# A change to a kernel

A Trainium2 kernel in Tile for eight cores. Each change is traced through the code before it is run; then its result is given, and at the end why.

## The inputs

From the reference program:

~~~python
kernel_name = 'mk_macaron_d1_jaxref_r8_a09fb3'
_drawn_inputs = setup_float32
def setup_float32(seed: int=0):
    np.random.seed(seed)
    _w = jnp.asarray
    def _L0_attn_setup():
        import jax, jax.numpy as jnp
        import numpy as np
        HIDDEN = 256
        HEADS = 16
        HEAD_DIM = HIDDEN // HEADS
        NEG = -10000000000.0
        key = jax.random.key(0)
        k1, k2, k3 = jax.random.split(key, 3)
        x = jax.random.normal(k1, (2, 256, HIDDEN), dtype=jnp.float32)
        w_qkv = jax.random.normal(k2, (HIDDEN, 3 * HIDDEN), dtype=jnp.float32) / np.sqrt(HIDDEN)
        w_out = jax.random.normal(k3, (HIDDEN, HIDDEN), dtype=jnp.float32) / np.sqrt(HIDDEN)
        return {'x': x, 'w_qkv': w_qkv, 'w_out': w_out}
    _L0_attn_in = _L0_attn_setup()
    def _L0_ffn_setup():
        import jax, jax.numpy as jnp
        import numpy as np
        B, S, H, E, I, TOPK = (1, 128, 256, 16, 128, 2)
        SCALE = 1.0
        key = jax.random.key(0)
        k0, k1, k2, k3 = jax.random.split(key, 4)
        hidden_states = jax.random.normal(k0, (B, S, H), dtype=jnp.float32)
        gate_w = jax.random.normal(k1, (E, H), dtype=jnp.float32) * 0.02
        gate_up_proj = jax.random.normal(k2, (E, H, 2 * I), dtype=jnp.float32) / np.sqrt(H)
        down_proj = jax.random.normal(k3, (E, I, H), dtype=jnp.float32) / np.sqrt(I)
        return {'hidden_states': hidden_states, 'gate_w': gate_w, 'gate_up_proj': gate_up_proj, 'down_proj': down_proj}
    _L0_ffn_in = _L0_ffn_setup()
    _d = {'L0_attn_x': _L0_attn_in['x'], 'L0_attn_w_qkv': _L0_attn_in['w_qkv'], 'L0_attn_w_out': _L0_attn_in['w_out'], 'L0_ffn_gate_w': _L0_ffn_in['gate_w'], 'L0_ffn_gate_up_proj': _L0_ffn_in['gate_up_proj'], 'L0_ffn_down_proj': _L0_ffn_in['down_proj']}
    _x0 = _d['L0_attn_x']
    _d['L0_attn_x'] = jax.random.normal(jax.random.fold_in(jax.random.key(0), 1), (16, 256, 256), dtype=_x0.dtype)
    del _x0
    return _d
def setup_float32(seed=0):
    import zlib
    import numpy as np
    out = dict(_drawn_inputs(seed))
    spreads = {}
    factors = {}
    for name, (base, spread) in spreads.items():
        noise = np.random.default_rng([zlib.crc32(name.encode()), seed]).standard_normal(out[name].shape)
        drawn = base * np.exp(spread * noise) if base else spread * noise
        out[name] = jnp.asarray(drawn.astype(out[name].dtype))
    for name, factor in factors.items():
        out[name] = (out[name] * factor).astype(out[name].dtype)
    return out
def setup_inputs():
    return {k: jnp.asarray(v).astype(jnp.bfloat16) for k, v in setup_float32(0).items()}
~~~

## The kernel

This version passes the check below.

~~~python
import numpy as np
import ml_dtypes
import concourse.bass as bass
from concourse import mybir
from concourse.bass import MemoryType
from concourse.libnrt import PhysicalAddress, get_dma_mask_from_physical, logical_to_physical_core_id
BF = mybir.dt.bfloat16
F32 = mybir.dt.float32
U16 = mybir.dt.uint16
ALU = mybir.AluOpType
ACT = mybir.ActivationFunctionType
P = 128
EPS = 1e-5
LO = 1e-20
NW0 = 16
HI = 1e30
ENG = (mybir.EngineType.PE, mybir.EngineType.Activation, mybir.EngineType.DVE)
def input_shard_spec():
    return {"L0_attn_x": (("core_a", "core_b", "hbm"), None, None)}
def _consts():
    c = np.zeros((P, 128 + 32 + 128 + 128 + 128), np.float32)
    c[:, 0:128] = np.eye(P)
    for t in range(P):
        c[t, 128 + (127 - t) // 4] = 16.0 ** ((127 - t) % 4)
    c[:, 160:288] = 1.0
    blk = (np.arange(P) // 32) % 2
    c[:, 288:416] = (blk == 0)[None, :]
    c[:, 416:544] = (blk == 1)[None, :]
    m = np.zeros((P, 2), np.float32)
    m[:, 0] = (np.arange(P) // 16) % 2 == 0
    m[:, 1] = (np.arange(P) // 16) % 2 == 1
    return c.astype(ml_dtypes.bfloat16), m
def kernel(tc, ins, outs):
    nc = tc.nc
    x_d = ins["L0_attn_x"]
    wqkv_d = ins["L0_attn_w_qkv"]
    wout_d = ins["L0_attn_w_out"]
    gw_d = ins["L0_ffn_gate_w"]
    gup_d = ins["L0_ffn_gate_up_proj"]
    dn_d = ins["L0_ffn_down_proj"]
    out_d = outs[0]
    cb, cm = _consts()
    cb_d = nc.inline_tensor(cb, name="kconst_bf")
    cm_d = nc.inline_tensor(cm, name="kconst_f32")
    from contextlib import ExitStack
    with ExitStack() as es:
        W = es.enter_context(tc.tile_pool(name="w", bufs=1))
        A = es.enter_context(tc.tile_pool(name="act", bufs=1))
        T = es.enter_context(tc.tile_pool(name="tmp", bufs=2))
        PS = es.enter_context(tc.tile_pool(name="ps", bufs=2, space=MemoryType.PSUM))
        block = es.enter_context(ExitStack())
        block.enter_context(tc.block(schedule_with_timeline_sim=True))
        cur = [0]
        def tmp(shape, dt, name):
            return T.tile(shape, dt, name=f"{name}_{cur[0]}")
        def ps(shape, dt, name):
            return PS.tile(shape, dt, name=name, tag=f"ps{cur[0]}")
        wmb = [PS.tile([P, 512], F32, name="wm", tag="sc", bufs=4)]
        def warm(src, n):
            w = src.shape[1]
            with tc.high_priority(offset=-4000):
                for _ in range(n):
                    nc.tensor.matmul(wmb[0][:, 0:w], src[:, 0:128], src, start=True, stop=True)
        x0 = A.tile([P, 4, 256], BF, name="x0")
        xv = x_d.rearrange("s (tt p) h -> p (s tt) h", p=P)
        nc.sync.dma_start(out=x0[:, 0:2, :], in_=xv[:, 0:2, :])
        cst = W.tile([P, 544], BF, name="cst")
        nc.scalar.dma_start(out=cst[:], in_=cb_d[:, :])
        gwn = W.tile([16, 256], BF, name="gwn")
        nc.scalar.dma_start(out=gwn[:], in_=gw_d[:, :])
        nc.sync.dma_start(out=x0[:, 2:4, :], in_=xv[:, 2:4, :])
        msk = W.tile([P, 2], F32, name="msk")
        nc.scalar.dma_start(out=msk[:], in_=cm_d[:, :])
        gv = gup_d.rearrange("(a b) (g q) n -> a g b (q n)", a=4, g=32)
        wgh = [W.tile([P, 4, 1024], BF, name=f"wg{h}") for h in range(2)]
        for h in range(2):
            for a in range(4):
                nc.sync.dma_start(out=wgh[h][32 * a : 32 * a + 32], in_=gv[a, :, :, 1024 * h : 1024 * h + 1024])
        wg = [wgh[q // 4][:, :, (q % 4) * 256 : (q % 4 + 1) * 256] for q in range(8)]
        wdt = W.tile([P, 4, 1024], BF, name="wd")
        dv = dn_d.rearrange("(a b) (g q) n -> a g b (q n)", a=4, g=32)
        for a in range(4):
            nc.sync.dma_start(out=wdt[32 * a : 32 * a + 32], in_=dv[a])
        wd = [wdt[:, :, q * 256 : (q + 1) * 256] for q in range(4)]
        wqkv = W.tile([P, 2, 768], BF, name="wqkv")
        nc.sync.dma_start(out=wqkv[:], in_=wqkv_d.rearrange("(c p) n -> p c n", p=P))
        wout = W.tile([P, 2, 256], BF, name="wout")
        nc.sync.dma_start(out=wout[:], in_=wout_d.rearrange("(c p) n -> p c n", p=P))
        wz = W.tile([P, 256], BF, name="wz")
        nc.vector.memset(wz[:].bitcast(F32), 0.0)
        warm(wz[:], NW0)
        ident = cst[:, 0:128]
        msel = cst[:, 128:160]
        ones = cst[:, 160:288]
        selk = [cst[:, 288:416], cst[:, 416:544]]
        cmask = W.tile([P, 2, 256], F32, name="cmask")
        nc.gpsimd.memset(cmask[:], 0.0)
        nc.gpsimd.affine_select(
            out=cmask[:], in_=cmask[:], pattern=[[128, 2], [-1, 256]], compare_op=ALU.is_ge,
            fill=-1e30, base=0, channel_multiplier=1,
        )
        idf = W.tile([P, P], F32, name="idf")
        tri = W.tile([P, 2, 128], BF, name="tri")
        nc.gpsimd.memset(tri[:], 1.0)
        nc.gpsimd.affine_select(
            out=tri[:], in_=tri[:], pattern=[[0, 2], [1, 128]], compare_op=ALU.is_ge,
            fill=0.0, base=0, channel_multiplier=-1,
        )
        mhalf = W.tile([P, 4], F32, name="mhalf")
        nc.gpsimd.memset(mhalf[:], -0.5)
        mone = W.tile([P, 1], F32, name="mone")
        nc.gpsimd.memset(mone[:], -1.0)
        nc.gpsimd.tensor_copy(idf[:], ident)
        xz = [[[A.tile([P, 2, 128], BF, name=f"xz{s}_{t}_{j}") for j in range(4)] for t in range(2)] for s in range(2)]
        iz = [[[A.tile([P, 2, 128], BF, name=f"iz{s}_{t}_{h}") for h in range(2)] for t in range(2)] for s in range(2)]
        va = [A.tile([P, 2, 16, 17], BF, name=f"va{s}") for s in range(2)]
        def zero(eng, t):
            eng.memset(t[:].rearrange("p a b -> p (a b)").bitcast(F32), 0.0)
        for s in range(2):
            for t in range(2):
                for j in range(4):
                    zero(nc.gpsimd if s or t else nc.vector, xz[s][t][j])
        for s in range(2):
            for t in range(2):
                for h in range(2):
                    zero(nc.gpsimd, iz[s][t][h])
            nc.gpsimd.memset(va[s][:, :, :, 16:17], 1.0)
        cur[0] = 1
        gT_ps = ps([P, 2, 16], BF, "gT_ps")
        for c in range(2):
            nc.tensor.transpose(gT_ps[:, c, :], gwn[:, c * 128 : (c + 1) * 128], ident[0:16, 0:16])
        g1 = W.tile([P, 2, 16], BF, name="g1")
        nc.vector.tensor_copy(g1[:], gT_ps[:])
        gm_ps = ps([P, 16], F32, "gm_ps")
        for c in range(2):
            nc.tensor.matmul(gm_ps[:], ones, g1[:, c, :], start=(c == 0), stop=(c == 1))
        gsum = W.tile([P, 16], F32, name="gsum")
        nc.vector.tensor_scalar(gsum[:], gm_ps[:], -1.0, None, op0=ALU.mult)
        g1f = W.tile([P, 2, 16], F32, name="g1f")
        nc.gpsimd.tensor_copy(g1f[:], g1[:])
        def after(inst, prev):
            tc.add_manual_dep(
                inst.ins, prev.ins.name,
                mybir.DependencyInfo(mybir.DependencyClass.NoSync, mybir.DependencyReason.DATA),
                reason="one accumulation group open per PSUM bank",
            )
        def stats(x, mv):
            st = tmp([P, 6], F32, name="st")
            nc.vector.bn_stats(st[:], x)
            nc.vector.bn_aggr(mv, st[:])
        def rstd(mv, n, name):
            rs = tmp([P, n], F32, name=name)
            nc.gpsimd.tensor_scalar(rs[:], mv, EPS, 1.0, op0=ALU.add, op1=ALU.mult)
            nc.gpsimd.tensor_tensor(rs[:], rs[:], mhalf[:, 0:n], op=ALU.pow)
            return rs
        def transposes(tp, src, idn):
            for tt in range(len(src)):
                for c in range(2):
                    r = nc.tensor.transpose(
                        tp[:, c, tt * 128 : (tt + 1) * 128], src[tt][:, c * 128 : (c + 1) * 128], idn
                    )
            return r
        last_gu = [None]
        def ffn(s, x, raw, half_outer, done):
            tags, hr, cw, gu = [None] * 2, [None] * 2, [None] * 2, [None] * 2
            z, i_z = xz[s], iz[s]
            def prepare(tt):
                pre = ps([P, 512], F32, f"pre{tt}")
                tp = pre[:, 384:512].bitcast(BF).rearrange("p (c t) -> p c t", c=2)
                bank = PS.tile([P, 512], F32, name="rt", tag="sc", bufs=4)
                if raw:
                    xr_ps = bank[:, 0:128].bitcast(BF).rearrange("p (c t) -> p c t", c=2)
                else:
                    xr_ps = pre[:, 0:256].rearrange("p (c t) -> p c t", c=2)
                lg = bank[:, 384:400]
                tg = bank[:, 400:496]
                xdt = BF if raw else F32
                transposes(xr_ps, [x[tt]], ident if raw else idf[:])
                xr = tmp([P, 2, 128], xdt, name="xr" if raw else "xrf")
                nc.scalar.copy(xr[:], xr_ps)
                if raw:
                    warm(xr[:].rearrange("p a b -> p (a b)"), 3)
                mv = tmp([P, 2], F32, name="mv")
                xc = tmp([P, 256], BF, name="xc")
                stats(x[tt], mv[:])
                nc.vector.tensor_scalar(
                    xc[:].rearrange("p (q g) -> p q g", q=8), x[tt].rearrange("p (g q) -> p q g", q=8),
                    mv[:, 0:1], None, op0=ALU.subtract,
                )
                if raw or s == 0:
                    warm(xc[:], 3)
                transposes(tp, [xc[:]], ident)
                for j in range(4):
                    sl = slice(32 * j, 32 * j + 32)
                    zz = z[tt][j][sl]
                    if tt == 0:
                        nc.vector.tensor_copy(zz, tp[sl])
                    else:
                        nc.scalar.copy(zz, tp[sl])
                mm = [(c, (g1 if raw else g1f)[:, c, :]) for c in range(2)]
                for n, (c, g) in enumerate(mm):
                    nc.tensor.matmul(lg, xr[:, c, :], g, start=(n == 0), stop=(n == len(mm) - 1))
                mx = tmp([P, 8], F32, name="mx")
                ix = tmp([P, 8], U16, name="ix")
                ls = tmp([P, 16], F32, name="ls")
                nc.vector.scalar_tensor_tensor(ls[:], gsum[:], mv[:, 0:1], lg, op0=ALU.mult, op1=ALU.add)
                nc.vector.max(mx[:], ls[:])
                nc.vector.max_index(ix[:], mx[:], ls[:])
                tr = tmp([P, 2, 32], BF, name="tr")
                nc.vector.tensor_tensor(
                    tr[:], ix[:, 0:2].unsqueeze(2).to_broadcast([P, 2, 32]),
                    msel.unsqueeze(1).to_broadcast([P, 2, 32]), op=ALU.mult,
                )
                nc.tensor.matmul(tg[:, 0:64], ones, tr[:].rearrange("p b c -> p (b c)"), start=True, stop=True)
                for k in range(2):
                    nc.tensor.matmul(tg[:, 64:96], selk[k], tr[:, k, :], start=(k == 0), stop=(k == 1))
                tags[tt] = tmp([P, 96], U16, name="tags")
                nc.vector.tensor_copy(tags[tt][:], tg)
                if raw or s == 0:
                    warm(z[tt][0][:, 0, :], 5)
                rs = rstd(mv[:, 1:2], 1, "rsf")
                hr[tt] = tmp([P, 1], F32, name="hr")
                r2 = tmp([P, 1], F32, name="r2")
                nc.gpsimd.tensor_scalar(hr[tt][:], rs[:], 0.5, 1.0, op0=ALU.mult, op1=ALU.mult)
                nc.gpsimd.tensor_tensor(r2[:], hr[tt][:], hr[tt][:], op=ALU.mult)
                nrs = tmp([P, 1], F32, name="nrs")
                nc.gpsimd.tensor_scalar(nrs[:], rs[:], -1.0, 1.0, op0=ALU.mult, op1=ALU.mult)
                p = tmp([P, 2], F32, name="p")
                nc.scalar.activation(p[:], mx[:, 0:2], ACT.Exp, scale=nrs[:])
                nc.gpsimd.tensor_scalar(p[:], p[:], 1.0, 1.6e38, op0=ALU.add, op1=ALU.min)
                cs = tmp([P, 1], F32, name="cs")
                nc.gpsimd.tensor_tensor(cs[:], p[:, 0:1], p[:, 1:2], op=ALU.add)
                nc.gpsimd.tensor_tensor(cs[:], cs[:], mone[:], op=ALU.pow)
                cw[tt] = tmp([P, 2], F32, name="cw")
                nc.gpsimd.tensor_scalar(cw[tt][:], p[:], cs[:], r2[:], op0=ALU.mult, op1=ALU.mult)
            def split(tt):
                return s == 1 and tt == 1
            def part(tt, k):
                return gu[tt][k] if split(tt) else gu[tt][:, k, :]
            def gate_up(tt, k, qs):
                for q in qs:
                    r = nc.tensor.matmul_sparse(
                        part(tt, k), z[tt][q % 4][:, q // 4, :],
                        tags[tt][:, k * 32 : (k + 1) * 32], wg[q],
                        start=(q == 0 and (k == 0 or split(tt))), stop=(q == 7 and (k == 1 or split(tt))),
                    )
                    if raw and s == 1 and q == 0:
                        after(r, last_gu[0])
                last_gu[0] = r
            def expert_mid(tt):
                inter = tmp([P, 4, 2, 32], BF, name="inter")
                th = tmp([P, 2, 128], F32, name="th")
                for k in range(2) if split(tt) else [None]:
                    t, g = (th[:], gu[tt][:, :, 0:128]) if k is None else (th[:, k, :], gu[tt][k][:, 0:128])
                    nc.scalar.activation(t, g, ACT.Tanh, scale=hr[tt][:])
                    nc.vector.scalar_tensor_tensor(t, t, 1.0, g, op0=ALU.add, op1=ALU.mult)
                for k in range(2):
                    nc.vector.scalar_tensor_tensor(
                        inter[:, :, k, :], th[:, k, :].rearrange("p (g q) -> p q g", q=4),
                        cw[tt][:, 1 - k : 2 - k], part(tt, k)[:, 128:256].rearrange("p (g q) -> p q g", q=4),
                        op0=ALU.mult, op1=ALU.mult,
                    )
                if raw or s == 0:
                    warm(inter[:].rearrange("p a b c -> p (a b c)"), 3)
                return inter
            def down(tt, inter):
                iy = ps([P, 512], F32, "iy")
                itp = iy[:, 0:128].bitcast(BF).rearrange("p (a b) -> p a b", a=2)
                y = iy[:, 256:512]
                for qq in range(2):
                    nc.tensor.transpose(
                        itp[:, qq, :], inter[:, 2 * qq : 2 * qq + 2, :, :].rearrange("p a b c -> p (a b c)"), ident
                    )
                cp = nc.scalar.copy if tt == 0 or (s == 1 and not raw) else nc.vector.tensor_copy
                cp(i_z[tt][0][0:64], itp[0:64])
                cp(i_z[tt][1][64:128], itp[64:128])
                for q in range(4):
                    nc.tensor.matmul_sparse(
                        y, i_z[tt][q % 2][:, q // 2, :], tags[tt][:, 64:96], wd[q],
                        start=(q == 0), stop=(q == 3),
                    )
                done(tt, y)
            for tt in range(2):
                prepare(tt)
            yield
            for tt in range(2):
                gu[tt] = ps([P, 2, 256], F32, f"gu{tt}")
                if split(tt):
                    other = PS.tile([P, 512], F32, name="gu1k", tag="sc", bufs=4)
                    gu[tt] = (gu[tt][:, 0, :], other[:, 0:256])
            for qs in [range(0, 4), range(4, 8)] if half_outer else [range(8)]:
                for tt in range(2):
                    for k in range(2):
                        gate_up(tt, k, qs)
            yield
            mid = [expert_mid(tt) for tt in range(2)]
            for tt in range(2):
                down(tt, mid[tt])
            yield
        def attn_in(s, x):
            mv = tmp([P, 2, 2], F32, name="mva")
            xn = tmp([P, 2, 256], BF, name="xn")
            for tt in range(2):
                stats(x[:, tt, :], mv[:, tt, :])
            rs = [rstd(mv[:, tt, 1:2], 1, "rs") for tt in range(2)]
            for tt in range(2):
                nc.vector.tensor_scalar(
                    xn[:, tt, :], x[:, tt, :], mv[:, tt, 0:1], rs[tt][:],
                    op0=ALU.subtract, op1=ALU.mult,
                )
            tp = ps([P, 2, 256], BF, "xT")
            transposes(tp, [xn[:, 0, :], xn[:, 1, :]], ident)
            xt = tmp([P, 2, 256], BF, name="xt")
            (nc.scalar.copy if s == 0 else nc.vector.tensor_copy)(xt[:], tp[:])
            yield
            qT = tmp([P, 2, 2, 256], BF, name="qT")
            kT = tmp([P, 2, 256], BF, name="kT")
            for m in range(2):
                qk = ps([P, 2, 256], F32, "qk")
                for n, off in enumerate((256, 0)):
                    for c in range(2):
                        nc.tensor.matmul(
                            qk[:, n, :], wqkv[:, c, off + m * 128 : off + (m + 1) * 128], xt[:, c, :],
                            start=(c == 0), stop=(c == 1),
                        )
                nc.scalar.copy(kT[:, m, :], qk[:, 0, :])
                nc.vector.tensor_scalar(qT[:, 0, m, :], qk[:, 1, :], msk[:, 0:1], None, op0=ALU.mult)
                nc.scalar.activation(qT[:, 1, m, :], qk[:, 1, :], ACT.Copy, scale=msk[:, 1:2])
            def values():
                pv = ps([P, 2, 256], F32, "pv")
                for tt in range(2):
                    for c in range(2):
                        nc.tensor.matmul(
                            pv[:, tt, :], xt[:, c, tt * 128 : (tt + 1) * 128], wqkv[:, c, 512:768],
                            start=(c == 0), stop=(c == 1),
                        )
                nc.vector.tensor_copy(
                    va[s][:, :, :, 0:16], pv[:].rearrange("p t (h d) -> p t h d", h=16)
                )
            yield qT, kT, values
        def attn(s, x, qT, kT, values):
            heads = [(m, b, a) for m in range(2) for b in range(2) for a in range(4)]
            scores = [None] * 16
            pt = [tmp([P, 384], BF, name=f"pt{i}") for i in range(16)]
            for i, (m, b, a) in enumerate(heads):
                sc = PS.tile([P, 512], F32, name="sc", tag="sc", bufs=4)
                sl = slice(32 * a, 32 * a + 32)
                nc.tensor.matmul(
                    sc[:, 0:256], kT[sl, m, 0:128], qT[sl, b, m, :], start=True, stop=True,
                    tile_position=(32 * a, 0),
                )
                scores[i] = nc.tensor.matmul(
                    sc[:, 256:384], kT[sl, m, 128:256], qT[sl, b, m, 128:256],
                    start=True, stop=True, tile_position=(32 * a, 0),
                )
                if i == 3:
                    values()
                nc.scalar.activation(pt[i][:], sc[:, 0:384], ACT.Exp, scale=0.25)
                v3 = pt[i][:].rearrange("p (x n) -> p x n", n=128)[:, 0:3:2, :]
                if i % 4 == 0:
                    nc.vector.tensor_tensor(v3, v3, tri[:], op=ALU.mult)
                else:
                    nc.gpsimd.affine_select(
                        out=v3, in_=v3, pattern=[[0, 2], [1, 128]], compare_op=ALU.is_ge,
                        fill=0.0, base=0, channel_multiplier=-1,
                    )
            yield
            xo = A.tile([P, 2, 256], F32, name=f"x2_{s}")
            l = tmp([P, 2, 16], F32, name="l")
            def combine(guard):
                o = tmp([P, 2, 256], BF, name="o")
                pos = [ps([P, 16, 17], F32, f"po{tt}") for tt in range(2)]
                for i, (m, b, a) in enumerate(heads):
                    hd = m * 8 + a * 2 + b
                    r = nc.tensor.matmul(
                        pos[0][:, hd, :], pt[i][:, 0:128], va[s][:, 0, hd, :], start=True, stop=True
                    )
                    if guard:
                        after(r, scores[15])
                    for n, c in enumerate((128, 256)):
                        nc.tensor.matmul(
                            pos[1][:, hd, :], pt[i][:, c : c + 128], va[s][:, n, hd, :], start=(n == 0), stop=(n == 1)
                        )
                for tt in range(2):
                    po = pos[tt]
                    rc = tmp([P, 16, 1], F32, name="rc")
                    nc.vector.reciprocal(rc[:], po[:, :, 16:17])
                    if guard:
                        nc.vector.tensor_copy(l[:, tt, :], po[:, :, 16])
                    nc.vector.tensor_tensor(
                        o[:, tt, :].rearrange("p (h d) -> p h d", h=16), po[:, :, 0:16],
                        rc[:].to_broadcast([P, 16, 16]), op=ALU.mult,
                    )
                return o
            def project(o):
                ob = ps([P, 512], F32, "ob")
                otp = ob[:, 0:256].bitcast(BF).rearrange("p (c t) -> p c t", c=2)
                transposes(otp, [o[:, 0, :], o[:, 1, :]], ident)
                oT = tmp([P, 2, 256], BF, name="oT")
                nc.vector.tensor_copy(oT[:], otp)
                pr = ps([P, 2, 256], F32, "pr")
                for tt in range(2):
                    for c in range(2):
                        nc.tensor.matmul(
                            pr[:, tt, :], oT[:, c, tt * 128 : (tt + 1) * 128], wout[:, c, :],
                            start=(c == 0), stop=(c == 1),
                        )
                for tt in range(2):
                    nc.vector.tensor_tensor(xo[:, tt, :], pr[:, tt, :], x[:, tt, :], op=ALU.add)
            o = combine(True)
            lc = tmp([P, 2, 16], F32, name="lc")
            bad = tmp([P, 32], BF, name="bad")
            nc.vector.tensor_scalar(lc[:], l[:], LO, HI, op0=ALU.max, op1=ALU.min)
            nc.vector.tensor_tensor(
                bad[:], lc[:].rearrange("p a b -> p (a b)"), l[:].rearrange("p a b -> p (a b)"), op=ALU.not_equal
            )
            bp = ps([P, 32], F32, "bp")
            nc.tensor.matmul(bp[0:1, :], ones[:, 0:1], bad[:], start=True, stop=True)
            bi = tmp([P, 1], F32, name="bi")
            bu = tmp([P, 1], mybir.dt.int32, name="bu")
            nc.vector.reduce_sum(bi[0:1, :], bp[0:1, :], axis=mybir.AxisListType.X)
            nc.vector.tensor_copy(bu[0:1, :], bi[0:1, :])
            rv = nc.values_load(bu[0:1, 0:1], engines=ENG, min_val=0, max_val=4096)
            project(o)
            with tc.If(rv > 0):
                for i, (m, b, a) in enumerate(heads):
                    sl = slice(32 * a, 32 * a + 32)
                    sq = ps([P, 2, 256], F32, "sq")
                    for tt in range(2):
                        nc.tensor.matmul(
                            sq[:, tt, :], qT[sl, b, m, tt * 128 : (tt + 1) * 128], kT[sl, m, :],
                            start=True, stop=True, tile_position=(32 * a, 0),
                        )
                    sm = tmp([P, 2, 256], F32, name="sm")
                    nm = tmp([P, 2], F32, name="nm")
                    nc.vector.tensor_tensor(sm[:], sq[:], cmask[:], op=ALU.add)
                    nc.vector.reduce_max(nm[:], sm[:], axis=mybir.AxisListType.X)
                    nc.vector.tensor_scalar(nm[:], nm[:], -0.25, None, op0=ALU.mult)
                    pn = tmp([P, 2, 256], BF, name="pn")
                    for tt in range(2):
                        nc.scalar.activation(pn[:, tt, :], sm[:, tt, :], ACT.Exp, scale=0.25, bias=nm[:, tt : tt + 1])
                    pT = ps([P, 384], BF, "pT")
                    nc.tensor.transpose(pT[:, 0:128], pn[:, 0, 0:128], ident)
                    nc.tensor.transpose(pT[:, 128:256], pn[:, 1, 0:128], ident)
                    nc.tensor.transpose(pT[:, 256:384], pn[:, 1, 128:256], ident)
                    nc.vector.tensor_copy(pt[i][:], pT[:])
                project(combine(False))
            yield xo
        mine = [A.tile([P, 256], BF, name=f"mine{i}") for i in range(4)]
        def ffn1(s):
            cur[0] = s
            x1 = A.tile([P, 2, 256], F32, name=f"x1_{s}")
            xs = [x0[:, 2 * s + tt, :] for tt in range(2)]
            return x1, ffn(
                s, xs, True, True, lambda tt, y: nc.vector.tensor_tensor(x1[:, tt, :], y, xs[tt], op=ALU.add)
            )
        def ffn2(s, x2):
            cur[0] = s
            xs = [x2[:, tt, :] for tt in range(2)]
            return ffn(
                s, xs, False, False,
                lambda tt, y: nc.vector.tensor_tensor(mine[2 * s + tt][:], y, xs[tt], op=ALU.add),
            )
        def step(s, g):
            cur[0] = s
            return next(g)
        x1a, f1a = ffn1(0)
        x1b, f1b = ffn1(1)
        for i in (0, 1, 0, 0):
            step(i, (f1a, f1b)[i])
        ia = attn_in(0, x1a)
        step(0, ia)
        qka = step(0, ia)
        step(1, f1b)
        step(1, f1b)
        with tc.high_priority(offset=3000):
            ib = attn_in(1, x1b)
            step(1, ib)
        aa = attn(0, x1a, *qka)
        step(0, aa)
        qkb = step(1, ib)
        x2a = step(0, aa)
        ab = attn(1, x1b, *qkb)
        step(1, ab)
        wmb[0] = PS.tile([P, 512], F32, name="wm2", tag="sc", bufs=4)
        x2b = step(1, ab)
        fa = ffn2(0, x2a)
        step(0, fa)
        fb = ffn2(1, x2b)
        step(1, fb)
        step(0, fa)
        step(0, fa)
        step(1, fb)
        step(1, fb)
        block.close()
        every = [A.tile([P, 7, 256], BF, name=f"every{i}") for i in range(4)]
        ov = out_d.rearrange("(r s) (tt p) h -> s tt p r h", s=2, p=P)
        with tc.collective(
            replica_groups=[list(range(8))], shared_outs=[e[:] for e in every], sems=4
        ) as cc:
            for arm in tc.SwitchCoreId([mybir.EngineType.Pool, mybir.EngineType.SP]):
                rank = arm.logical % 8
                node = arm.node_id_4
                phys = [
                    logical_to_physical_core_id(arm.logical - rank + r, node, trn_type="TRN2") for r in range(8)
                ]
                masks = [get_dma_mask_from_physical(p, phys[0]) for p in phys]
                if rank:
                    pa = PhysicalAddress.from_phys(phys[0], node_id=node)
                    for i in range(4):
                        cc.remote_dma(
                            every[i][:, rank - 1, :], mine[i][:], remote_sem=cc.sems[i], pid=pa.pnc,
                            routing_id=pa.rid, dma_engine_mask=masks[rank],
                        )
                else:
                    cc.wait_entry_barrier(synchronizes=[e[:] for e in every])
                    for i in range(4):
                        nc.sync.dma_start(out=ov[i // 2, i % 2][:, 0:1, :], in_=mine[i][:].unsqueeze(1))
                        cc.wait_inc(cc.sems[i], sum(m.bit_count() for m in masks[1:]), acquire=[every[i][:]])
                        nc.sync.dma_start(out=ov[i // 2, i % 2][:, 1:8, :], in_=every[i][:])
~~~

## The check

Each version is built for the chip and then run in the instruction-level simulator with its race detector on. The run must end, and the outputs must be finite and agree with the reference within bounds. A version can fail by a data race, a semaphore race, a deadlock, NaN or inf, wrong values, a read of memory that it has not written, or a refusal by the build. The simulator fills memory that was never written with NaN and refuses most reads of bytes that still belong to an earlier tile. Tile gives a tile its slot at its first write; tiles of one tag take their slots in the order in which the code first writes them, while other ready work may be reordered; a deadlock over slots is found when the kernel is built.

## Change 1, to the kernel above

~~~diff
--- before.py
+++ after.py
@@ -366,7 +366,7 @@
                     )
             yield
             xo = A.tile([P, 2, 256], F32, name=f"x2_{s}")
-            l = tmp([P, 2, 16], F32, name="l")
+            rc = tmp([P, 2, 16], F32, name="rc")
             def combine(guard):
                 o = tmp([P, 2, 256], BF, name="o")
                 pos = [ps([P, 16, 17], F32, f"po{tt}") for tt in range(2)]
@@ -383,13 +383,10 @@
                         )
                 for tt in range(2):
                     po = pos[tt]
-                    rc = tmp([P, 16, 1], F32, name="rc")
-                    nc.vector.reciprocal(rc[:], po[:, :, 16:17])
-                    if guard:
-                        nc.vector.tensor_copy(l[:, tt, :], po[:, :, 16])
+                    nc.vector.reciprocal(rc[:, tt, :], po[:, :, 16])
                     nc.vector.tensor_tensor(
                         o[:, tt, :].rearrange("p (h d) -> p h d", h=16), po[:, :, 0:16],
-                        rc[:].to_broadcast([P, 16, 16]), op=ALU.mult,
+                        rc[:, tt, :].unsqueeze(2).to_broadcast([P, 16, 16]), op=ALU.mult,
                     )
                 return o
             def project(o):
@@ -409,17 +406,17 @@
                     nc.vector.tensor_tensor(xo[:, tt, :], pr[:, tt, :], x[:, tt, :], op=ALU.add)
             o = combine(True)
             lc = tmp([P, 2, 16], F32, name="lc")
-            bad = tmp([P, 32], BF, name="bad")
-            nc.vector.tensor_scalar(lc[:], l[:], LO, HI, op0=ALU.max, op1=ALU.min)
-            nc.vector.tensor_tensor(
-                bad[:], lc[:].rearrange("p a b -> p (a b)"), l[:].rearrange("p a b -> p (a b)"), op=ALU.not_equal
+            good = tmp([P, 32], BF, name="good")
+            nc.gpsimd.tensor_scalar(lc[:], rc[:], 1 / HI, 1 / LO, op0=ALU.max, op1=ALU.min)
+            nc.gpsimd.tensor_tensor(
+                good[:], lc[:].rearrange("p a b -> p (a b)"), rc[:].rearrange("p a b -> p (a b)"), op=ALU.is_equal
             )
             bp = ps([P, 32], F32, "bp")
-            nc.tensor.matmul(bp[0:1, :], ones[:, 0:1], bad[:], start=True, stop=True)
+            nc.tensor.matmul(bp[0:1, :], ones[:, 0:1], good[:], start=True, stop=True)
             bi = tmp([P, 1], F32, name="bi")
             bu = tmp([P, 1], mybir.dt.int32, name="bu")
             nc.vector.reduce_sum(bi[0:1, :], bp[0:1, :], axis=mybir.AxisListType.X)
-            nc.vector.tensor_copy(bu[0:1, :], bi[0:1, :])
+            nc.vector.tensor_scalar(bu[0:1, :], bi[0:1, :], -1.0, 32.0 * P, op0=ALU.mult, op1=ALU.add)
             rv = nc.values_load(bu[0:1, 0:1], engines=ENG, min_val=0, max_val=4096)
             project(o)
             with tc.If(rv > 0):
~~~

### Trace

**Step 1. Inventory, in diff order.**
- Hunk 1: the `l` tile [P,2,16] F32 goes. `rc` with the same shape is created once per `attn`, outside `combine` (tag `rc_0` or `rc_1`, pool `tmp`, bufs 2).
- Hunk 2: the per-`tt` `rc` [P,16,1] and the guarded copy into `l` go. `reciprocal` now writes `rc[:, tt, :]` from `po[:, :, 16]`. The multiply broadcasts `rc[:, tt, :].unsqueeze(2)`.
- Hunk 3: `bad` becomes `good`. The clamp and compare move from DVE to Pool, act on reciprocals with bounds 1/HI and 1/LO, and use `is_equal`. The count into `bu` becomes 4096 minus the sum.

**Step 2. Shapes of the reciprocal and the multiply.** `pos` tiles are [P,16,17], so `po[:, :, 16]` is [P,16] with step 17 elements, the same operand that the removed copy read. The output `rc[:, tt, :]` is [P,16], step 1: 16 elements on both sides. For tt=0 it covers bytes 0..63 of the row, for tt=1 bytes 64..127. The broadcast goes [P,16] → [P,16,1] → [P,16,16], which matches `po[:, :, 0:16]` and the rearranged `o`. The same form stands at `ix[:, 0:2].unsqueeze(2).to_broadcast([P, 2, 32])`. The multiply has one PSUM tensor input (`po`) and one SBUF tensor input (`rc`), so the limit of one PSUM tensor input for a VectorE instruction, as the Trainium skill's PSUM page gives it, is kept.

**Step 3. Who writes every byte of `rc` before Pool reads it?** `o = combine(True)` runs `for tt in range(2)`, so both halves are written before `nc.gpsimd.tensor_scalar(lc[:], rc[:], ...)`. That is 32 elements per partition on all 128 partitions. In `po`, column 16 of each head is filled by the matmuls: `hd = m * 8 + a * 2 + b` gives 0 for the first trip (0,0,0), 7 for (0,1,3), and 15 for (1,1,3). All sixteen values of `hd` occur. No byte is left unwritten.

**Step 4. Legality of the Pool operands.** GpSimd has no PSUM access. `rc`, `lc` and `good` all come from `tmp`, the SBUF pool `T`; `po` is read only by DVE. A two-op `tensor_scalar` on Pool with immediates already stands at `op0=ALU.add, op1=ALU.min`; here the pair is max, min. The Pool `tensor_tensor` takes two F32 inputs and writes BF, values 0 or 1, exact in bf16. The Trainium skill does not list which comparison ops Pool's `tensor_tensor` accepts. A comparison is an elementwise ALU op like the `pow`, `mult` and `add` used on that engine; no printed line speaks against it, and a small doubt stays.

**Step 5. Is the test equivalent?** `LO = 1e-20`, `HI = 1e30`, so the bounds are 1e-30 and 1e20, both normal fp32. A reciprocal in between passes max and min unchanged, and `lc == rc` bit for bit gives 1. Zero sum: rc is inf, min gives 1e20, unequal, 0. Infinite sum: rc is 0, max gives 1e-30, unequal, 0. A NaN compares unequal to anything, 0. Rounding of the reciprocal near a bound shifts the threshold only slightly, and the fallback path is itself a valid softmax.

**Step 6. The count.** The matmul has lhsT `ones[:, 0:1]` (128×1) and moving `good` (128×32), giving one row of 32 sums, each 128 when all is good. `reduce_sum` gives 4096.0. Then 4096·(−1.0) + 32.0·128 = 0, stored as int32. With three bad entries: 4093 → 3. With all bad: 0 → 4096. The range `min_val=0, max_val=4096` holds at both ends, and `tc.If(rv > 0)` keeps its meaning. Every partial sum is an integer below 2^24, exact in fp32. A flipped sign or wrong total would always enter the branch; neither occurs.

**Step 7. Can the shared `rc` be corrupted by the second `combine`?** Under the `If`, `project(combine(False))` makes DVE rewrite `rc`, while Pool reads it outside. Program order is: Pool reads, `good`, matmul, `reduce_sum`, `bu`, `values_load`, then the branch. The load depends on `good`, so both Pool reads have ended before the branch is decided. Tile also records the write-after-read on this tile by itself. The multiply of `combine(False)` reads the `rc` written just ahead of it on DVE, a tracked read-after-write. Within `combine(True)` the two halves do not overlap. After the `If` nothing reads `rc`, and the other sequence uses its own tag. No unordered pair exists.

**Step 8. Pool to Pool through `lc`.** Pool's consecutive instructions are no barrier between Q7 cores. Here both instructions cover the same 128 partitions, so each core reads only the partitions it wrote, and Tile tracks the dependency as well. `rc` comes from DVE and `good` goes to PE: cross-engine edges on pool tiles, which Tile turns into semaphores.

**Step 9. Slots and deadlock.** `bp` still sits between `po1` and `ob` under tag `ps0` or `ps1` with two slots, and now waits on two Pool ops. `po0` and `po1` are released after DVE's reads: the reciprocal and the multiply, with no need of `bp`. Pool's new work needs `rc`, `lc` and `good`, each the first tile of its tag, created once per sequence, with two slots. Nothing Pool must finish earlier waits on `ob` or `pr`: the affine selects write `pt`, already consumed by `combine`. No cycle. `rc` formerly took up to four tiles per sequence through two slots; now it takes one. Its two slots grow by 64 bytes each before padding, while the tag `l` disappears.

**Step 10. Removed accesses and leftovers.** The removed DVE copy was the only writer of `l`; no remaining line names `l` or `bad`. `guard` is still used for `after(r, scores[15])`, so the accumulation-group ordering stays. The engines inside the `If` are still PE, Activation and DVE, as in `ENG`; Pool's new work lies outside it.

**Step 11. Weighing.** No certain fault was found. The riskiest new access is the rewrite of the hoisted `rc` under the `If` against Pool's reads; it is closed by `rv = nc.values_load(bu[0:1, 0:1], ...)`, which depends on those reads, and by Tile's own tracking. The residue is a possible build objection to `is_equal` on Pool with bf16 output. The forecast is a pass.

Verdict before the run: it passes the check (chance of passing: 88 in 100).

### Result

The version was refused by the build.

~~~text
AssertionError: tensor_tensor on nc.gpsimd: is_equal with in0 dt.float32, in1 dt.float32 and out dt.bfloat16 has no Pool-engine datapath: with a floating-point out the Pool engine runs only pow, or add, subtract and mult on floating-point inputs (neuron-cc: NCC_IBIR766 "the Pool engine only supports pow/add/subtract/mult for float TensorTensor", or NCC_IXCG966 / NCC_IXCG083 when in0 is a 32- or 64-bit integer); use nc.vector.tensor_tensor
~~~

## Trying a fix

The build refuses a `tensor_tensor` on `nc.gpsimd`: `is_equal` with in0 and in1 float32 and out bfloat16. The operands are those of the compare that change 1 moved: `lc` and `rc` are F32 tiles and `good` is BF. With a floating-point output, the message allows Pool only `pow`, or `add`, `subtract` and `mult` on floating-point inputs. The line `nc.gpsimd.tensor_tensor(` before `good[:]` set it off; the old compare ran on DVE. Steps 4 and 11 left this as a doubt only. A repair can run the exact compare on an engine that has it, which the message names. A Pool subtraction would still need a comparison afterwards. The other printed Pool `tensor_tensor` calls use only `mult`, `add` and `pow`, so only this line changes.

~~~diff
--- before.py
+++ after.py
@@ -409,5 +409,5 @@
             good = tmp([P, 32], BF, name="good")
             nc.gpsimd.tensor_scalar(lc[:], rc[:], 1 / HI, 1 / LO, op0=ALU.max, op1=ALU.min)
-            nc.gpsimd.tensor_tensor(
+            nc.vector.tensor_tensor(
                 good[:], lc[:].rearrange("p a b -> p (a b)"), rc[:].rearrange("p a b -> p (a b)"), op=ALU.is_equal
             )
~~~

The removed code ran `not_equal` on `nc.vector` with the same shapes and dtypes, so `is_equal` there should build. The clamp stays on Pool, and the shared reciprocals and the inverted count stay. The new Pool-to-DVE edge through `lc` is tracked by Tile, and no tile or slot is added. What remains is a fault the refusal hid: the max and min pair on Pool, the count written to int32, or a changed schedule. Each looks unlikely. Chance of passing: 91 in 100.

The patched version passed the check.

The run confirms that the compare builds on VectorE and that the Pool clamp, the shared `rc` and the inverted count pass with it; the patched version was not run on a chip. The patch cures the fault for the check: the refused instruction is gone. It gives up one part of the change, the compare on Pool. The run does not show that a bad sum takes the branch. No other printed line needs mending.

## Why change 1 failed

The rule that decides the case comes from the message: Pool's `tensor_tensor` takes a short list of ops when its output is floating-point, and a comparison is not among them. The build applies it to the instruction's op and dtypes, so no schedule or value matters.

Before the change these lines were protected because the compare, then `not_equal` into `bad`, ran on `nc.vector`. Pool's `tensor_tensor` calls used only ops on the list.

On a chip. The build refuses this version, so no program exists and nothing reaches a chip.

The trace in hindsight. Step 4 went wrong. It saw the deciding line and the F32 inputs with BF output, but closed on "A comparison is an elementwise ALU op like the `pow`, `mult` and `add` used on that engine". That carried support for three ops over to a fourth without a source, and rested partly on "no printed line speaks against it". The residue in step 11 named `is_equal` on Pool with bf16 output, yet was weighed as small.

The printed code gave a warning, though not proof: the passing kernel kept its one comparison of this kind on `nc.vector`, so the moved one had no precedent on its new engine. The exact list of ops comes from the message. The patched version bears this out: the same compare passes on VectorE, while the max and min clamp stays on Pool.

Step 6 also overstates one aside, which did not decide the result: "A flipped sign or wrong total would always enter the branch" is not true in general. An added constant below 4096 in place of `32.0 * P` would make `bu` negative on a good run, and `rv > 0` would be false. The sums in steps 5 and 6 that bear on the patched version hold on recount: 32·128 = 4096, and zero for a good run.

To carry over. When a comparison moves from VectorE to Pool as a `tensor_tensor` with floating-point output, check the op itself against Pool's short list (`pow`, or `add`, `subtract` and `mult` on floating-point inputs); other ops working there is no evidence for it.
